# A change to a kernel

A Trainium2 kernel in raw Bass. Each change is traced through the code before it is run; then its result is given, and at the end why.

## The inputs

From the reference program:

~~~python
kernel_name = 'mk_xattn_seq_d2_seqx_r8_737aa5'
~~~

The reference program's inputs, by name, type and shape:

~~~text
x: float32 [16, 128, 256]
ctx_2048: float32 [16, 128, 256]
mask_Bx1xSxS2_ff0: float32 [16, 1, 128, 128]
L0_xattn_Wq: float32 [256, 256]
L0_xattn_bq: float32 [256]
L0_xattn_Wk: float32 [256, 64]
L0_xattn_bk: float32 [64]
L0_xattn_Wv: float32 [256, 64]
L0_xattn_bv: float32 [64]
L0_xattn_Wo: float32 [256, 256]
L0_xattn_bo: float32 [256]
L0_xattn_gamma: float32 [256]
L0_xattn_beta: float32 [256]
L1_xattn_Wq: float32 [256, 256]
L1_xattn_bq: float32 [256]
L1_xattn_Wk: float32 [256, 64]
L1_xattn_bk: float32 [64]
L1_xattn_Wv: float32 [256, 64]
L1_xattn_bv: float32 [64]
L1_xattn_Wo: float32 [256, 256]
L1_xattn_bo: float32 [256]
L1_xattn_gamma: float32 [256]
L1_xattn_beta: float32 [256]
~~~

## The kernel

This version passes the check below. Parts that the changes do not touch are left out, as marked.

~~~python
from contextlib import ExitStack
import concourse.bass as bass
import numpy as np
from concourse import mybir
F32 = mybir.dt.float32
BF16 = mybir.dt.bfloat16
I32 = mybir.dt.int32
ALU = mybir.AluOpType
ACT = mybir.ActivationFunctionType
AX = mybir.AxisListType
P = 128
LAYERS, BATCH, L, S, D = 2, 16, 128, 128, 256
HEADS, KV, HD = 32, 8, 8
GROUP = HEADS // KV
KT = D // P
UNITS = LAYERS * BATCH
PARTS = 3
TERM_ROWS = PARTS * HD * PARTS
MAX_ROW = TERM_ROWS
STACK_ROWS = MAX_ROW + PARTS
RING = 4
STRIPS, PAIR = 4, 2
STRIP = 32
V_COLS = PAIR * (STRIPS * STRIP + HD)
KVD = KV * HD
SCALE = float(HD) ** -0.5
EPS = 1e-6
TWO_ONES = float(np.array([0x3F803F80], np.uint32).view(np.float32)[0])
HALF = GROUP * L // 2
CONTEXT_LOADS = (((0, 1), None), ((1, 2), None), ((2, 5), None), ((5, 8), 0), ((8, 11), 1), ((11, 16), 3))
X_T_LOADS = (((0, 1), None), ((1, 2), None), ((2, 4), None), ((4, 8), 1), ((8, 12), 4), ((12, 16), 7))
X_LOADS = (((0, 2), 1), ((2, 5), 2), ((5, 8), 4), ((8, 12), 6), ((12, 16), 9))
ROWS_PHASE, W_O_PHASE, LATER_W_PHASE = 0, 2, 10
KV_PLAN = {0: ((2, 2, 2), (3, 4, 4), (4, 6, 6)), 1: ((5, 2, 2), (6, 4, 4), (7, 6, 6)),
           2: ((8, 2, 2), (9, 4, 4), (10, 6, 6))}
K_PLAN = {(t, slot): b for t, plan in KV_PLAN.items() for b, slot, _ in plan}
V_PLAN = {(t, slot): b for t, plan in KV_PLAN.items() for b, _, slot in plan}
for n, late in enumerate(range(11, BATCH)):
    K_PLAN[4 + 2 * n, 4] = late
    V_PLAN[5 + 2 * n, 4] = late
O_BANK_PHASES = 2
CLEARED = (0, 4, 8, 16)
LAST_PHASE = UNITS + 4
def live(u):
    return 0 <= u < UNITS
def first_layer(u):
    return 0 <= u < BATCH
def need(engine, sem, count):
    if count > 0:
        engine.wait_ge(sem, count)
def group_of(loads, b):
    return next(n for n, ((low, high), _) in enumerate(loads) if low <= b < high)
def q_reads(u):
    return max(4 * u - 2, 0)
def projected(plan, t, slot):
    return 2 + sum((at, s) < (t, slot) for at, s in plan)
def cross_attention(nc, x, x_t, c_t, mask, w_q, w_kv, w_o, b_q, b_k, b_v, rows, out):
    with ExitStack() as ctx:
        def sb(name, shape, dt):
            return ctx.enter_context(nc.sbuf_tensor(name, shape, dt))
        def sem(name):
            return ctx.enter_context(nc.semaphore(name))
        q_scratch = nc.dram_tensor("q_scratch", (UNITS, PARTS, P, KT * L), BF16).ap()
        k_scratch = nc.dram_tensor("k_scratch", (BATCH, LAYERS, HD, PARTS, KV * S), BF16).ap()
        x_sb = sb("x_sb", [P, BATCH, D], F32)
        xT_sb = sb("xT_sb", [P, BATCH, KT, L], F32)
        cT_sb = sb("cT_sb", [P, BATCH, KT, S], F32)
# ... lines 68 to 70 left out
        wo_sb = sb("wo_sb", [P, LAYERS, KT, D], F32)
        bq_sb = sb("bq_sb", [P, LAYERS, KT], F32)
        bq_scaled = sb("bq_scaled", [P, LAYERS, KT], F32)
        bk_sb = sb("bk_sb", [LAYERS * KVD, 1], F32)
        bv_sb = sb("bv_sb", [P, LAYERS, KVD], F32)
        rows_sb = sb("rows_sb", [P, LAYERS, 3, D], F32)
        identf = sb("identf", [P, P], F32)
        qT = sb("qT", [P, 2, KT * L], F32)
        kT = sb("kT", [P, 2, S], F32)
        q_rest = sb("q_rest", [P, KT * L], F32)
        k_rest = sb("k_rest", [P, S], F32)
        head_q_rest = sb("head_q_rest", [P, L], F32)
        head_k_rest = sb("head_k_rest", [P, S], F32)
        q_parts = sb("q_parts", [P, 2, PARTS, KT * L], BF16)
        k_parts = sb("k_parts", [P, 2, PARTS, S], BF16)
        q_stack = sb("q_stack", [P, RING, HEADS, L], BF16)
        k_stack = sb("k_stack", [P, RING, KV, S], BF16)
        row_max = sb("row_max", [P, 2, HEADS], F32)
# ... lines 89 to 91 left out
        v_ones = sb("v_ones", [P, LAYERS, BATCH, V_COLS], F32)
        probs = sb("probs", [P, 2, KV, GROUP * L], F32)
# ... lines 94 to 96 left out
        attnT = sb("attnT", [P, KT, L], F32)
# ... lines 98 to 110 left out
        def bank(name):
            return ctx.enter_context(nc.psum_tensor(name, [P, 512], F32))
        s_bank = [bank("s_bank0"), bank("s_bank1")]
        t_bank = [bank("t_bank0"), bank("t_bank1")]
        oT_bank = bank("oT_bank")
        o_bank = bank("o_bank")
        qk_bank = bank("qk_bank")
        misc_bank = bank("misc_bank")
        weights_loaded = sem("weights_loaded")
        kv_weights_loaded = sem("kv_weights_loaded")
        biases_loaded = sem("biases_loaded")
        bv_loaded = sem("bv_loaded")
        rows_loaded = sem("rows_loaded")
        wo_loaded = sem("wo_loaded")
# ... lines 125 to 131 left out
        v_padded = sem("v_padded")
        v_padded_later = sem("v_padded_later")
        bias_scaled = sem("bias_scaled")
# ... lines 135 to 141 left out
        k_read = sem("k_read")
        v_ready = sem("v_ready")
        head_q_split = sem("head_q_split")
        head_k_split = sem("head_k_split")
        q_split = sem("q_split")
        k_split = sem("k_split")
        q_stored = [sem("q_stored0"), sem("q_stored1")]
        k_stored = [sem("k_stored0"), sem("k_stored1")]
        q_loaded = sem("q_loaded")
        k_loaded = sem("k_loaded")
        scores_ready = sem("scores_ready")
# ... lines 153 to 158 left out
        exp_done = sem("exp_done")
        oT_ready = sem("oT_ready")
        oT_copied = sem("oT_copied")
# ... lines 162 to 165 left out
        attnT_copied = sem("attnT_copied")
        proj_ready = sem("proj_ready")
# ... lines 168 to 174 left out
        NORM_STEPS = 4
        SPLIT_STEPS = 3
        MAX_STEPS = 4
        def wait_k_split(engine, b):
            if b == 0:
                engine.wait_ge(head_k_split, SPLIT_STEPS)
            else:
                engine.wait_ge(k_split, SPLIT_STEPS * b)
        block = ctx.enter_context(nc.Block())
        @block.sync
        def _(sp):
            def load_context(n):
                (low, high), _ = CONTEXT_LOADS[n]
                sp.dma_start(cT_sb[:, low:high], c_t.rearrange("p (b k) l -> p b k l", b=BATCH)[:, low:high]
                             ).then_inc(context_loaded[n], 16)
            def load_x_t(n):
                (low, high), _ = X_T_LOADS[n]
                sp.dma_start(xT_sb[:, low:high], x_t.rearrange("p (b k) l -> p b k l", b=BATCH)[:, low:high]
                             ).then_inc(x_t_loaded[n], 16)
# ... lines 194 to 196 left out
            def store_q(u):
                if u == 0:
                    sp.wait_ge(head_q_split, 2 + SPLIT_STEPS)
                sp.wait_ge(q_split, SPLIT_STEPS * (u + 1))
                sp.dma_start(q_scratch[u].rearrange("a p n -> p a n"), q_parts[:, u % 2]).then_inc(q_stored[u % 2], 16)
            def store_k(b):
                wait_k_split(sp, b)
                for part in range(PARTS):
                    sp.dma_start(k_scratch[b, :, :, part].rearrange("a d (h s) -> (a d) h s", h=KV),
                                 k_parts[:, b % 2, part]).then_inc(k_stored[b % 2], 16)
            def load_q(u):
                need(sp, scoresT_ready, KV * (u - RING + 1))
                sp.wait_ge(q_stored[u % 2], 16 * (u // 2 + 1))
                need(sp, q_loaded, 16 * u)
                sp.dma_start(q_stack[0:TERM_ROWS, u % RING].rearrange("p h l -> p (h l)"),
                             q_scratch[u].rearrange("a (d h) n -> (a d) (h n)", d=HD).unsqueeze(1)
                             .broadcast_to([PARTS * HD, PARTS, HEADS * L])).then_inc(q_loaded, 16)
            def load_k(u):
                b, layer = u % BATCH, u // BATCH
                if layer == 0:
                    sp.wait_ge(k_stored[b % 2], 16 * PARTS * (b // 2 + 1))
                if u == 0:
                    sp.wait_ge(k_padded, 1)
                need(sp, k_loaded, 16 * u)
                sp.dma_start(k_stack[0:TERM_ROWS, u % RING].rearrange("p h s -> p (h s)"),
                             k_scratch[b, layer].rearrange("d a n -> (d a) n").partition_broadcast(PARTS)
                             ).then_inc(k_loaded, 16)
            def load_max(u):
                sp.wait_ge(max_split, MAX_STEPS * (u + 1))
                need(sp, max_loaded, 16 * u)
                sp.dma_start(q_stack[MAX_ROW:STACK_ROWS, u % RING],
                             max_parts[:, u % 2].rearrange("p (o l) -> p o l", o=1)).then_inc(max_loaded, 16)
            def head():
                sp.dma_start(wq_sb[:, 0], w_q[0].rearrange("(k p) n -> p k n", p=P)).then_inc(weights_loaded, 16)
                load_x_t(0)
                sp.dma_start(wkv_sb[:].rearrange("p k a n -> p k (a n)"),
                             w_kv.rearrange("(k p) n -> p k n", p=P)).then_inc(kv_weights_loaded, 16)
                load_context(0)
                load_x_t(1)
                load_context(1)
                store_q(0)
                store_k(0)
                load_q(0)
                load_k(0)
                load_context(2)
                load_x_t(2)
                store_q(1)
                store_k(1)
            def phase(t):
                if live(t + 1):
                    load_q(t + 1)
                    load_k(t + 1)
                u = t - 5
                if live(u) and not first_layer(u):
                    sp.wait_ge(affine_step, 2 * (u + 1))
                    sp.dma_start(out[u - BATCH], x_sb[:, u - BATCH]).then_inc(y_left, 16)
                if live(t - 1):
                    load_max(t - 1)
                for n, (_, at) in enumerate(CONTEXT_LOADS):
                    if at == t:
                        load_context(n)
                for n, (_, at) in enumerate(X_T_LOADS):
                    if at == t:
                        load_x_t(n)
                if t == ROWS_PHASE:
                    sp.dma_start(rows_sb[:].rearrange("p a r n -> p (a r n)"),
                                 rows.partition_broadcast(P)).then_inc(rows_loaded, 16)
                for n, (_, at) in enumerate(X_LOADS):
                    if at == t:
                        load_x(n)
                if t == W_O_PHASE:
                    sp.dma_start(wo_sb[:, 0], w_o[0].rearrange("(k p) n -> p k n", p=P)).then_inc(wo_loaded, 16)
                if t == LATER_W_PHASE:
                    sp.dma_start(wq_sb[:, 1], w_q[1].rearrange("(k p) n -> p k n", p=P)).then_inc(later_weights_loaded, 16)
                    sp.dma_start(wo_sb[:, 1], w_o[1].rearrange("(k p) n -> p k n", p=P)).then_inc(later_weights_loaded, 16)
                if live(t + 2):
                    store_q(t + 2)
                for slot in range(KV):
                    if (t, slot) in K_PLAN:
                        store_k(K_PLAN[t, slot])
            head()
            for t in range(LAST_PHASE + 1):
                phase(t)
            sp.wait_ge(y_left, 16 * BATCH)
            for n in range(2):
                sp.wait_ge(q_stored[n], 16 * UNITS // 2)
                sp.wait_ge(k_stored[n], 16 * PARTS * BATCH // 2)
        @block.gpsimd
        def _(pool):
            def split(f, rest, parts, step, done):
                need(pool, step, done)
                nc.gpsimd.tensor_tensor(rest, f, parts[0], ALU.subtract).then_inc(step, 1)
                nc.gpsimd.tensor_tensor(parts[1], f, parts[0], ALU.subtract).then_inc(step, 1)
                pool.wait_ge(step, done + 2)
                nc.gpsimd.tensor_tensor(parts[2], rest, parts[1], ALU.subtract).then_inc(step, 1)
            def split_q(u):
                pool.wait_ge(q_read, q_reads(u + 1))
                n = L if u == 0 else KT * L
                split(qT[:, u % 2, 0:n], q_rest[:, 0:n], [q_parts[:, u % 2, a, 0:n] for a in range(PARTS)],
                      q_split, SPLIT_STEPS * u)
            def split_k(b):
                pool.wait_ge(k_read, 2 * (b + 1))
                split(kT[:, b % 2], k_rest[:], [k_parts[:, b % 2, a] for a in range(PARTS)],
                      k_split, SPLIT_STEPS * (b - 1))
            def split_max(u):
                parts, done = max_parts[:, u % 2], MAX_STEPS * u
                pool.wait_ge(max_negated, u + 1)
                need(pool, max_loaded, 16 * (u - 1))
                nc.gpsimd.tensor_copy(parts, max_neg[:]).then_inc(max_split, 1)
# ... lines 306 to 327 left out
            def affine(u):
                layer, b = u // BATCH, u % BATCH
                pool.wait_ge(norm_step, NORM_STEPS * (u + 1))
                nc.gpsimd.tensor_tensor(scaled[:], normed[:], rows_sb[:, layer, 1], ALU.mult).then_inc(affine_step, 1)
                pool.wait_ge(affine_step, 2 * u + 1)
                pool.wait_ge(x_bo_ready, u + 1)
                nc.gpsimd.tensor_tensor(x_sb[:, b], scaled[:], rows_sb[:, layer, 2], ALU.add).then_inc(affine_step, 1)
            def clear_values(low, high, done):
                flat = v_ones[:, :, low:high]
                nc.gpsimd.memset(flat, 0.0).then_inc(v_padded_later, 1)
                pool.wait_ge(v_padded_later, done + 1)
                for layer in range(LAYERS):
                    for a in range(PAIR):
                        first = a * STRIPS * STRIP + PAIR * HD + a
                        nc.gpsimd.memset(v_ones[:, layer, low:high, first:first + 3 * STRIP + 1:STRIP], 1.0
                                         ).then_inc(v_padded_later, 1)
            def head():
                nc.gpsimd.memset(identf[:], 0.0).then_inc(ident_step, 1)
                nc.gpsimd.memset(minus_half[:], -0.5)
                pool.wait_ge(ident_step, 1)
                nc.gpsimd.affine_select(out=identf[:], in_=identf[:], compare_op=ALU.not_equal, fill=1.0, base=0,
                                        pattern=[[-1, P]], channel_multiplier=1).then_inc(ident_step, 1)
                split_q(0)
                clear_values(CLEARED[1], CLEARED[2], 0)
                pool.wait_ge(mask_step, 2)
                nc.gpsimd.partition_all_reduce(mask_any[:], mask_top[:], P, bass.bass_isa.ReduceOp.max
                                               ).then_inc(mask_reduced, 1)
                split_q(1)
                split_k(1)
                clear_values(CLEARED[2], CLEARED[3], 1 + LAYERS * PAIR)
            def phase(t):
                if live(t - 5):
                    affine(t - 5)
                if live(t - 1):
                    split_max(t - 1)
                if live(t - 4):
                    inverse_deviation(t - 4)
                if live(t - 3):
                    add_bias(t - 3)
                if live(t + 2):
                    split_q(t + 2)
                for slot in range(KV):
                    if (t, slot) in K_PLAN:
                        split_k(K_PLAN[t, slot])
# ... lines 372 to 375 left out
        def _(act):
            def exp(u, kv):
                act.wait_ge(scoresT_ready, KV * u + kv + 1)
                if kv == 0:
                    need(act, oT_ready, u - 1)
                nc.scalar.activation(probs[:, u % 2, kv], t_bank[kv % 2][:], ACT.Exp).then_inc(exp_done, 1)
            def read_q(u, k, bank):
                layer = u // BATCH
                act.wait_ge(q_projected, 1 if u == 0 else 2 * (u + 1))
                if k == 0 and u >= 2:
                    act.wait_ge(q_split, SPLIT_STEPS * (u - 1))
                    act.wait_ge(q_stored[u % 2], 16 * (u // 2))
                    if u == 2:
                        act.wait_ge(head_q_split, 2 + SPLIT_STEPS)
                for q in (qT[:, u % 2, k * L:(k + 1) * L], q_parts[:, u % 2, 0, k * L:(k + 1) * L]):
                    nc.scalar.activation(q, bank[:, k * L:(k + 1) * L], ACT.Identity,
                                         bias=bq_scaled[:, layer, k:k + 1], scale=SCALE).then_inc(q_read, 1)
            def read_k(b, source):
                act.wait_ge(k_projected, b + 1)
                if b >= 2:
                    wait_k_split(act, b - 2)
                    act.wait_ge(k_stored[b % 2], 16 * PARTS * (b // 2))
                for k in (kT[:, b % 2], k_parts[:, b % 2, 0]):
                    nc.scalar.activation(k, source[:, 0:S], ACT.Identity, bias=bk_sb[:, 0:1]).then_inc(k_read, 1)
            def copy_oT(u):
                act.wait_ge(oT_ready, u + 1)
                need(act, o_ready, u)
                nc.scalar.activation(oT_sb[:], oT_bank[:], ACT.Copy).then_inc(oT_copied, 1)
            def copy_attnT(u):
                act.wait_ge(attnT_ready, u + 1)
                need(act, proj_ready, u)
                nc.scalar.activation(attnT[:], o_bank[:, 0:D].rearrange("p (k l) -> p k l", k=KT),
                                     ACT.Copy).then_inc(attnT_copied, 1)
            def copy_yT(u):
                act.wait_ge(yT_ready, u + 1)
                nc.scalar.activation(xT_sb[:, u], qk_bank[:, 0:D].rearrange("p (k l) -> p k l", k=KT),
                                     ACT.Copy).then_inc(yT_copied, 1)
            def head():
                act.dma_start(bq_sb[:], b_q).then_inc(biases_loaded, 16)
                act.dma_start(bk_sb[:], b_k).then_inc(biases_loaded, 16)
                for n in range(2):
                    low, high = n * BATCH // 2, (n + 1) * BATCH // 2
                    act.dma_start(mask_sb[:, low:high], mask[low:high].rearrange("b o l s -> l (b o) s")
                                  ).then_inc(mask_loaded[n], 16)
                act.dma_start(bv_sb[:].rearrange("p a n -> p (a n)"), b_v.partition_broadcast(P)).then_inc(bv_loaded, 16)
                act.wait_ge(biases_loaded, 32)
                nc.scalar.activation(bq_scaled[:], bq_sb[:], ACT.Copy, scale=SCALE).then_inc(bias_scaled, 1)
                act.wait_ge(bias_scaled, 1)
                read_q(0, 0, t_bank[0])
                read_k(0, qk_bank)
                read_q(1, 0, o_bank)
                read_q(1, 1, o_bank)
                read_k(1, oT_bank)
            def phase(t):
                def slot(kv):
                    if live(t - 2):
                        exp(t - 2, kv)
                    if kv == 0 and first_layer(t - 5):
                        copy_yT(t - 5)
                    if kv == 2 and live(t - 3):
                        copy_oT(t - 3)
                    if kv in (3, 4) and live(t + 2):
                        read_q(t + 2, kv - 3, qk_bank)
                    if kv == 5 and live(t - 3):
                        copy_attnT(t - 3)
                    if (t, kv) in K_PLAN:
                        read_k(K_PLAN[t, kv], o_bank if t <= O_BANK_PHASES else misc_bank)
                for kv in range(KV):
                    slot(kv)
            head()
# ... lines 446 to 448 left out
        def _(dve):
            def maximum(u, kv):
                dve.wait_ge(scores_ready, KV * u + kv + 1)
                if kv == 0:
                    need(dve, maxT_ready, u - 1)
                nc.vector.tensor_reduce(row_max[:, u % 2, GROUP * kv:GROUP * (kv + 1)],
                                        s_bank[kv % 2][:].rearrange("p (g s) -> p g s", g=GROUP),
                                        AX.X, ALU.max).then_inc(max_done, 1)
            def negate_max(u):
                dve.wait_ge(maxT_ready, u + 1)
                need(dve, max_split, MAX_STEPS * u)
                nc.vector.tensor_scalar(max_neg[:], misc_bank[0:PARTS * HEADS, 0:L], -1.0, None,
                                        ALU.mult).then_inc(max_negated, 1)
            def normalise(u):
                o = o_bank[:].rearrange("p (n c) -> p n c", c=STRIP)
                dve.wait_ge(o_ready, u + 1)
                nc.vector.reciprocal(recip[:], o[:, :, PAIR * HD:PAIR * (HD + 1)]).then_inc(recip_done, 1)
                dve.wait_ge(recip_done, u + 1)
                need(dve, attnT_ready, u)
                nc.vector.tensor_tensor(attn[:].rearrange("p (n a d) -> p n a d", a=PAIR, d=HD),
                                        o[:, :, 0:PAIR * HD].rearrange("p n (a d) -> p n a d", a=PAIR),
                                        recip[:].unsqueeze(3).broadcast_to([P, 16, PAIR, HD]),
                                        ALU.mult).then_inc(o_normed, 1)
            def add_input(u):
                dve.wait_ge(proj_ready, u + 1)
                dve.wait_ge(x_bo_ready, u + 1)
                need(dve, norm_step, NORM_STEPS * u)
                nc.vector.tensor_tensor(z[:], o_bank[:, 0:D], x_bo[:, u % 2], ALU.add).then_inc(norm_step, 1)
            def moments(u):
                done = NORM_STEPS * u
                dve.wait_ge(norm_step, done + 1)
                nc.vector.bn_stats(stats[:], z[:]).then_inc(norm_step, 1)
                dve.wait_ge(norm_step, done + 2)
                nc.vector.bn_aggr(mean_var[:], stats[:]).then_inc(norm_step, 1)
            def standardise(u):
                dve.wait_ge(rstd_step, 2 * (u + 1))
                need(dve, affine_step, 2 * u - 1)
                nc.vector.tensor_scalar(normed[:], z[:], mean_var[:, 0:1], rstd[:, 0:1],
                                        ALU.subtract, ALU.mult).then_inc(norm_step, 1)
            def values(b, source):
                dve.wait_ge(v_projected, b + 1)
                if b == CLEARED[1]:
                    dve.wait_ge(v_padded_later, 1 + LAYERS * PAIR)
                if b == CLEARED[2]:
                    dve.wait_ge(v_padded_later, 2 * (1 + LAYERS * PAIR))
                for layer in range(LAYERS):
                    to = v_ones[:, layer, b].rearrange("p (a x) -> p a x", a=PAIR)[:, :, 0:STRIPS * STRIP]
                    nc.vector.tensor_tensor(
                        to.rearrange("p a (j c) -> p a j c", c=STRIP)[:, :, :, 0:HD],
                        source[:, layer * KVD:(layer + 1) * KVD].rearrange("p (a j d) -> p a j d", a=PAIR, d=HD),
                        bv_sb[:, layer].rearrange("p (a j d) -> p a j d", a=PAIR, d=HD),
                        ALU.add).then_inc(v_ready, 1)
            def clear_values():
                nc.vector.memset(v_ones[:, :, CLEARED[0]:CLEARED[1]], 0.0).then_inc(v_padded, 1)
                dve.wait_ge(v_padded, 1)
                for layer in range(LAYERS):
                    for a in range(PAIR):
                        first = a * STRIPS * STRIP + PAIR * HD + a
                        nc.vector.memset(v_ones[:, layer, CLEARED[0]:CLEARED[1], first:first + 3 * STRIP + 1:STRIP], 1.0
                                         ).then_inc(v_padded, 1)
# ... lines 509 to 522 left out
            def head_key():
                parts = [k_parts[:, 0, a] for a in range(PARTS)]
                dve.wait_ge(k_read, 2)
                nc.vector.tensor_tensor(head_k_rest[:], kT[:, 0], parts[0], ALU.subtract).then_inc(head_k_split, 1)
                nc.vector.tensor_tensor(parts[1], kT[:, 0], parts[0], ALU.subtract).then_inc(head_k_split, 1)
                dve.wait_ge(head_k_split, 2)
                nc.vector.tensor_tensor(parts[2], head_k_rest[:], parts[1], ALU.subtract).then_inc(head_k_split, 1)
            def head():
                nc.vector.memset(k_stack[64:96].rearrange("p r h l -> p (r h l)").bitcast(F32), TWO_ONES
                                 ).then_inc(k_padded, 1)
                clear_values()
                head_query()
                head_key()
                dve.wait_ge(bv_loaded, 16)
                dve.wait_ge(v_padded, 1 + LAYERS * PAIR)
                values(0, misc_bank)
                for n in range(2):
                    dve.wait_ge(mask_loaded[n], 16)
                    nc.vector.tensor_reduce(mask_top[:, n:n + 1], mask_sb[:, n * BATCH // 2:(n + 1) * BATCH // 2],
                                            AX.XY, ALU.max, apply_absolute_value=True).then_inc(mask_step, 1)
                values(1, s_bank[1])
                dve.wait_ge(mask_reduced, 1)
                nc.vector.tensor_tensor(mask_most[:], mask_any[:, 0:1], mask_any[:, 1:2], ALU.max).then_inc(mask_step, 1)
                dve.wait_ge(mask_step, 3)
                nc.vector.tensor_scalar(no_mask_flag[:], mask_most[:], 0.0, None, ALU.is_equal).then_inc(flag_ready, 1)
            def phase(t):
                def slot(kv):
                    if live(t):
                        maximum(t, kv)
                    if kv == 1 and live(t - 1):
                        negate_max(t - 1)
                    if kv == 2 and live(t - 4):
                        add_input(t - 4)
                    if kv == 3 and live(t - 4):
                        moments(t - 4)
                    if kv == 4 and live(t - 3):
                        normalise(t - 3)
                    if kv == 6 and live(t - 4):
                        standardise(t - 4)
                    if (t, kv - 1) in V_PLAN:
                        values(V_PLAN[t, kv - 1], misc_bank)
                for kv in range(KV):
                    slot(kv)
# ... lines 566 to 569 left out
        def _(pe):
            def scores(u, kv, masked):
                n, r = KV * u + kv, u % RING
                if kv == 0:
                    pe.wait_ge(q_loaded, 16 * (u + 1))
                    pe.wait_ge(k_loaded, 16 * (u + 1))
                if n == 1:
                    pe.wait_ge(v_ready, 2 * LAYERS)
                need(pe, max_done, n - 1)
                for g in range(GROUP):
# ... lines 580 to 607 left out
            def key(b, bank):
                for k in range(KT):
                    mm = nc.tensor.matmul(bank[:, 0:S], wkv_sb[:, k, 0], cT_sb[:, b, k],
                                          start=(k == 0), stop=(k == KT - 1))
                mm.then_inc(k_projected, 1)
# ... lines 613 to 617 left out
            def project_q(u, n):
                layer, b = u // BATCH, u % BATCH
                if n == 0:
                    if u > 2:
                        pe.wait_ge(q_read, q_reads(u))
                    need(pe, yT_copied, min(u - 6, BATCH))
                    if u == BATCH:
                        pe.wait_ge(later_weights_loaded, 32)
                    if layer == 0:
                        pe.wait_ge(x_t_loaded[group_of(X_T_LOADS, b)], 16)
                    else:
                        pe.wait_ge(yT_copied, b + 1)
                    if u == 2:
                        pe.wait_ge(k_read, 2)
                query(u, n, qk_bank, n == 0)
            def project_k(b, t):
# ... lines 634 to 637 left out
                    key(b, o_bank)
                else:
                    pe.wait_ge(max_negated, t)
                    pe.wait_ge(v_ready, LAYERS * projected(V_PLAN, t, 4))
                    key(b, misc_bank)
            def project_v(b, t, slot):
                need(pe, max_negated, t)
                if t > O_BANK_PHASES:
                    pe.wait_ge(k_read, 2 * projected(K_PLAN, t, slot))
                pe.wait_ge(v_ready, LAYERS * b)
                value(b, misc_bank)
            def transpose_max(u):
                pe.wait_ge(max_done, KV * (u + 1))
                need(pe, max_negated, u)
                pe.wait_ge(k_read, 2 * projected(K_PLAN, u + 1, 0))
                pe.wait_ge(v_ready, LAYERS * projected(V_PLAN, u + 1, 0))
                for a in range(PARTS):
                    mm = nc.tensor.matmul(misc_bank[a * HEADS:(a + 1) * HEADS, 0:L], row_max[:, u % 2], identf[:],
                                          start=True, stop=True)
                mm.then_inc(maxT_ready, 1)
            def probs_v(u, a, half):
                if half == 0:
                    pe.wait_ge(exp_done, KV * u + STRIPS * (a + 1))
                    if a == 0:
                        need(pe, oT_copied, u)
                        if u == 0:
                            pe.wait_ge(k_read, 4)
                        if first_layer(u):
                            pe.wait_ge(v_ready, LAYERS * (u + 1))
                columns = slice(half * HALF, (half + 1) * HALF)
                for j in range(STRIPS):
                    kv = a * STRIPS + j
                    mm = nc.tensor.matmul(oT_bank[STRIP * j:STRIP * (j + 1), columns],
                                          v_ones[:, u // BATCH, u % BATCH, kv * STRIP:(kv + 1) * STRIP],
                                          probs[:, u % 2, kv, columns], start=(a == 0 and half == 0), stop=(a == PAIR - 1),
                                          skip_group_check=True)
                if a == PAIR - 1 and half == 1:
                    mm.then_inc(oT_ready, 1)
            def transpose_o(u):
                pe.wait_ge(oT_copied, u + 1)
                need(pe, norm_step, NORM_STEPS * (u - 1) + 1)
                pe.wait_ge(k_read, 2 * projected(K_PLAN, O_BANK_PHASES + 1, 0))
                for g in range(GROUP):
                    mm = nc.tensor.transpose(o_bank[:, g * P:(g + 1) * P], oT_sb[:, g * L:(g + 1) * L], identf[:])
                mm.then_inc(o_ready, 1)
            def transpose_attn(u):
                pe.wait_ge(o_normed, u + 1)
                for k in range(KT):
                    mm = nc.tensor.transpose(o_bank[:, k * L:(k + 1) * L], attn[:, k * P:(k + 1) * P], identf[:])
                mm.then_inc(attnT_ready, 1)
            def project_out(u, k):
                if k == 0:
                    pe.wait_ge(attnT_copied, u + 1)
                    if u == 0:
                        pe.wait_ge(wo_loaded, 16)
                mm = nc.tensor.matmul(o_bank[:, 0:D], attnT[:, k], wo_sb[:, u // BATCH, k],
                                      start=(k == 0), stop=(k == KT - 1))
                if k == KT - 1:
                    mm.then_inc(proj_ready, 1)
            def transpose_y(u):
                pe.wait_ge(affine_step, 2 * (u + 1))
                pe.wait_ge(q_read, q_reads(u + 7))
                for k in range(KT):
                    mm = nc.tensor.transpose(qk_bank[:, k * L:(k + 1) * L], x_sb[:, u, k * P:(k + 1) * P], identf[:])
                mm.then_inc(yT_ready, 1)
            def head():
                pe.wait_ge(weights_loaded, 16)
                pe.wait_ge(x_t_loaded[0], 16)
                for n in range(KT):
                    query(0, n, t_bank[n], True)
                pe.wait_ge(kv_weights_loaded, 16)
                pe.wait_ge(context_loaded[0], 16)
                key(0, qk_bank)
                value(0, misc_bank)
                pe.wait_ge(x_t_loaded[1], 16)
                for n in range(KT):
                    query(1, n, o_bank, n == 0)
                pe.wait_ge(context_loaded[1], 16)
                key(1, oT_bank)
                value(1, s_bank[1])
            def phase(t, masked):
                def slot(kv):
                    if live(t):
                        scores(t, kv, masked)
                    if live(t - 2):
                        scoresT(t - 2, kv, masked)
                    if (t, kv) in K_PLAN:
                        project_k(K_PLAN[t, kv], t)
                    if (t, kv) in V_PLAN:
                        project_v(V_PLAN[t, kv], t, kv)
                slot(0)
                if live(t - 4):
                    project_out(t - 4, 1)
                if first_layer(t - 5):
                    transpose_y(t - 5)
                slot(1)
                if live(t - 1):
                    transpose_max(t - 1)
                if live(t - 3):
                    probs_v(t - 3, 1, 0)
                slot(2)
                if live(t - 3):
                    probs_v(t - 3, 1, 1)
                if live(t + 2):
                    project_q(t + 2, 0)
                slot(3)
                if live(t + 2):
                    project_q(t + 2, 1)
                if live(t - 3):
                    transpose_o(t - 3)
                slot(4)
                slot(5)
                if live(t - 3):
                    transpose_attn(t - 3)
                slot(6)
                if live(t - 2):
                    probs_v(t - 2, 0, 0)
                slot(7)
                if live(t - 2):
                    probs_v(t - 2, 0, 1)
                if live(t - 3):
                    project_out(t - 3, 0)
            head()
            pe.wait_ge(ident_step, 2)
            pe.wait_ge(flag_ready, 1)
# ... lines 763 to 769 left out
def kernel(**inputs):
    import concourse.bacc as bacc
    from concourse.bass_utils import run_bass_kernel_spmd
    def both(name):
        return [np.asarray(inputs[f"L{n}_xattn_{name}"]) for n in range(LAYERS)]
# ... lines 775 to 778 left out
    def features_first(a):
        return a.reshape(BATCH, L, KT, P).transpose(3, 0, 2, 1).reshape(P, BATCH * KT, L)
# ... lines 781 to 795 left out
    args = [nc.dram_tensor(name, a.shape, mybir.dt.from_np(a.dtype), kind="ExternalInput").ap()
            for name, a in arrays.items()]
    result = nc.dram_tensor("result", (BATCH, L, D), F32, kind="ExternalOutput").ap()
    cross_attention(nc, *args, result)
    done = run_bass_kernel_spmd(nc, [arrays], core_ids=[0])
    return done.results[0]["result"]
~~~

## The check

Each version is built for the chip and then run in the instruction-level simulator with its race detector on. The run must end, and the outputs must be finite and agree with the reference within bounds. A version can fail by a data race, a semaphore race, a deadlock, NaN or inf, wrong values, a read of memory that it has not written, or a refusal by the build. The simulator fills memory that was never written with NaN and refuses most reads of bytes that still belong to an earlier tile.

## Change 1, to the kernel above

~~~diff
--- before.py
+++ after.py
@@ -18,7 +18,7 @@
 TERM_ROWS = PARTS * HD * PARTS
 MAX_ROW = TERM_ROWS
 STACK_ROWS = MAX_ROW + PARTS
-RING = 4
+RING, KEY_RING, PARTS_RING = 4, 3, 8
 STRIPS, PAIR = 4, 2
 STRIP = 32
 V_COLS = PAIR * (STRIPS * STRIP + HD)
@@ -26,20 +26,21 @@
 SCALE = float(HD) ** -0.5
 EPS = 1e-6
 TWO_ONES = float(np.array([0x3F803F80], np.uint32).view(np.float32)[0])
-HALF = GROUP * L // 2
 CONTEXT_LOADS = (((0, 1), None), ((1, 2), None), ((2, 5), None), ((5, 8), 0), ((8, 11), 1), ((11, 16), 3))
 X_T_LOADS = (((0, 1), None), ((1, 2), None), ((2, 4), None), ((4, 8), 1), ((8, 12), 4), ((12, 16), 7))
 X_LOADS = (((0, 2), 1), ((2, 5), 2), ((5, 8), 4), ((8, 12), 6), ((12, 16), 9))
 ROWS_PHASE, W_O_PHASE, LATER_W_PHASE = 0, 2, 10
+K_SLOT, V_SLOT = 3, 5
 KV_PLAN = {0: ((2, 2, 2), (3, 4, 4), (4, 6, 6)), 1: ((5, 2, 2), (6, 4, 4), (7, 6, 6)),
            2: ((8, 2, 2), (9, 4, 4), (10, 6, 6))}
 K_PLAN = {(t, slot): b for t, plan in KV_PLAN.items() for b, slot, _ in plan}
 V_PLAN = {(t, slot): b for t, plan in KV_PLAN.items() for b, _, slot in plan}
 for n, late in enumerate(range(11, BATCH)):
-    K_PLAN[4 + 2 * n, 4] = late
-    V_PLAN[5 + 2 * n, 4] = late
+    K_PLAN[4 + 2 * n, K_SLOT] = late
+    V_PLAN[5 + 2 * n, V_SLOT] = late
 O_BANK_PHASES = 2
-CLEARED = (0, 4, 8, 16)
+CLEARED = (0, 4, 8, 12, 16)
+CLEAR_STEPS = 1 + LAYERS * PAIR
 LAST_PHASE = UNITS + 4
 def live(u):
     return 0 <= u < UNITS
@@ -61,7 +62,7 @@
         def sem(name):
             return ctx.enter_context(nc.semaphore(name))
         q_scratch = nc.dram_tensor("q_scratch", (UNITS, PARTS, P, KT * L), BF16).ap()
-        k_scratch = nc.dram_tensor("k_scratch", (BATCH, LAYERS, HD, PARTS, KV * S), BF16).ap()
+        k_scratch = nc.dram_tensor("k_scratch", (BATCH, PARTS, LAYERS, HD, KV * S), BF16).ap()
         x_sb = sb("x_sb", [P, BATCH, D], F32)
         xT_sb = sb("xT_sb", [P, BATCH, KT, L], F32)
         cT_sb = sb("cT_sb", [P, BATCH, KT, S], F32)
@@ -76,13 +77,13 @@
         rows_sb = sb("rows_sb", [P, LAYERS, 3, D], F32)
         identf = sb("identf", [P, P], F32)
         qT = sb("qT", [P, 2, KT * L], F32)
-        kT = sb("kT", [P, 2, S], F32)
+        kT = sb("kT", [P, KEY_RING, S], F32)
         q_rest = sb("q_rest", [P, KT * L], F32)
         k_rest = sb("k_rest", [P, S], F32)
         head_q_rest = sb("head_q_rest", [P, L], F32)
         head_k_rest = sb("head_k_rest", [P, S], F32)
         q_parts = sb("q_parts", [P, 2, PARTS, KT * L], BF16)
-        k_parts = sb("k_parts", [P, 2, PARTS, S], BF16)
+        k_parts = sb("k_parts", [P, PARTS_RING, PARTS, S], BF16)
         q_stack = sb("q_stack", [P, RING, HEADS, L], BF16)
         k_stack = sb("k_stack", [P, RING, KV, S], BF16)
         row_max = sb("row_max", [P, 2, HEADS], F32)
@@ -201,9 +202,8 @@
                 sp.dma_start(q_scratch[u].rearrange("a p n -> p a n"), q_parts[:, u % 2]).then_inc(q_stored[u % 2], 16)
             def store_k(b):
                 wait_k_split(sp, b)
-                for part in range(PARTS):
-                    sp.dma_start(k_scratch[b, :, :, part].rearrange("a d (h s) -> (a d) h s", h=KV),
-                                 k_parts[:, b % 2, part]).then_inc(k_stored[b % 2], 16)
+                sp.dma_start(k_scratch[b].rearrange("c a d (h s) -> (a d h) c s", h=KV), k_parts[:, b % PARTS_RING]
+                             ).then_inc(k_stored[b % 2], 16)
             def load_q(u):
                 need(sp, scoresT_ready, KV * (u - RING + 1))
                 sp.wait_ge(q_stored[u % 2], 16 * (u // 2 + 1))
@@ -214,13 +214,13 @@
             def load_k(u):
                 b, layer = u % BATCH, u // BATCH
                 if layer == 0:
-                    sp.wait_ge(k_stored[b % 2], 16 * PARTS * (b // 2 + 1))
+                    sp.wait_ge(k_stored[b % 2], 16 * (b // 2 + 1))
                 if u == 0:
                     sp.wait_ge(k_padded, 1)
-                need(sp, k_loaded, 16 * u)
-                sp.dma_start(k_stack[0:TERM_ROWS, u % RING].rearrange("p h s -> p (h s)"),
-                             k_scratch[b, layer].rearrange("d a n -> (d a) n").partition_broadcast(PARTS)
-                             ).then_inc(k_loaded, 16)
+                need(sp, k_loaded, 16 * PARTS * u)
+                for part in range(PARTS):
+                    sp.dma_start(k_stack[part * HD * PARTS:(part + 1) * HD * PARTS, u % RING].rearrange("p h s -> p (h s)"),
+                                 k_scratch[b, :, layer].rearrange("c d n -> d c n")).then_inc(k_loaded, 16)
             def load_max(u):
                 sp.wait_ge(max_split, MAX_STEPS * (u + 1))
                 need(sp, max_loaded, 16 * u)
@@ -234,6 +234,7 @@
                 load_context(0)
                 load_x_t(1)
                 load_context(1)
+                sp.dma_start(bv_sb[:].rearrange("p a n -> p (a n)"), b_v.partition_broadcast(P)).then_inc(bv_loaded, 16)
                 store_q(0)
                 store_k(0)
                 load_q(0)
@@ -280,7 +281,7 @@
             sp.wait_ge(y_left, 16 * BATCH)
             for n in range(2):
                 sp.wait_ge(q_stored[n], 16 * UNITS // 2)
-                sp.wait_ge(k_stored[n], 16 * PARTS * BATCH // 2)
+                sp.wait_ge(k_stored[n], 16 * BATCH // 2)
         @block.gpsimd
         def _(pool):
             def split(f, rest, parts, step, done):
@@ -296,7 +297,7 @@
                       q_split, SPLIT_STEPS * u)
             def split_k(b):
                 pool.wait_ge(k_read, 2 * (b + 1))
-                split(kT[:, b % 2], k_rest[:], [k_parts[:, b % 2, a] for a in range(PARTS)],
+                split(kT[:, b % KEY_RING], k_rest[:], [k_parts[:, b % PARTS_RING, a] for a in range(PARTS)],
                       k_split, SPLIT_STEPS * (b - 1))
             def split_max(u):
                 parts, done = max_parts[:, u % 2], MAX_STEPS * u
@@ -332,10 +333,10 @@
                 pool.wait_ge(affine_step, 2 * u + 1)
                 pool.wait_ge(x_bo_ready, u + 1)
                 nc.gpsimd.tensor_tensor(x_sb[:, b], scaled[:], rows_sb[:, layer, 2], ALU.add).then_inc(affine_step, 1)
-            def clear_values(low, high, done):
-                flat = v_ones[:, :, low:high]
-                nc.gpsimd.memset(flat, 0.0).then_inc(v_padded_later, 1)
-                pool.wait_ge(v_padded_later, done + 1)
+            def clear_values(n):
+                low, high = CLEARED[n + 1:n + 3]
+                nc.gpsimd.memset(v_ones[:, :, low:high], 0.0).then_inc(v_padded_later, 1)
+                pool.wait_ge(v_padded_later, n * CLEAR_STEPS + 1)
                 for layer in range(LAYERS):
                     for a in range(PAIR):
                         first = a * STRIPS * STRIP + PAIR * HD + a
@@ -347,14 +348,15 @@
                 pool.wait_ge(ident_step, 1)
                 nc.gpsimd.affine_select(out=identf[:], in_=identf[:], compare_op=ALU.not_equal, fill=1.0, base=0,
                                         pattern=[[-1, P]], channel_multiplier=1).then_inc(ident_step, 1)
+                clear_values(0)
+                clear_values(1)
                 split_q(0)
-                clear_values(CLEARED[1], CLEARED[2], 0)
                 pool.wait_ge(mask_step, 2)
                 nc.gpsimd.partition_all_reduce(mask_any[:], mask_top[:], P, bass.bass_isa.ReduceOp.max
                                                ).then_inc(mask_reduced, 1)
                 split_q(1)
                 split_k(1)
-                clear_values(CLEARED[2], CLEARED[3], 1 + LAYERS * PAIR)
+                clear_values(2)
             def phase(t):
                 if live(t - 5):
                     affine(t - 5)
@@ -392,10 +394,11 @@
                                          bias=bq_scaled[:, layer, k:k + 1], scale=SCALE).then_inc(q_read, 1)
             def read_k(b, source):
                 act.wait_ge(k_projected, b + 1)
-                if b >= 2:
-                    wait_k_split(act, b - 2)
-                    act.wait_ge(k_stored[b % 2], 16 * PARTS * (b // 2))
-                for k in (kT[:, b % 2], k_parts[:, b % 2, 0]):
+                if b >= KEY_RING:
+                    wait_k_split(act, b - KEY_RING)
+                if b >= PARTS_RING:
+                    act.wait_ge(k_stored[b % 2], 16 * ((b - PARTS_RING) // 2 + 1))
+                for k in (kT[:, b % KEY_RING], k_parts[:, b % PARTS_RING, 0]):
                     nc.scalar.activation(k, source[:, 0:S], ACT.Identity, bias=bk_sb[:, 0:1]).then_inc(k_read, 1)
             def copy_oT(u):
                 act.wait_ge(oT_ready, u + 1)
@@ -413,13 +416,12 @@
             def head():
                 act.dma_start(bq_sb[:], b_q).then_inc(biases_loaded, 16)
                 act.dma_start(bk_sb[:], b_k).then_inc(biases_loaded, 16)
+                act.wait_ge(biases_loaded, 32)
+                nc.scalar.activation(bq_scaled[:], bq_sb[:], ACT.Copy, scale=SCALE).then_inc(bias_scaled, 1)
                 for n in range(2):
                     low, high = n * BATCH // 2, (n + 1) * BATCH // 2
                     act.dma_start(mask_sb[:, low:high], mask[low:high].rearrange("b o l s -> l (b o) s")
                                   ).then_inc(mask_loaded[n], 16)
-                act.dma_start(bv_sb[:].rearrange("p a n -> p (a n)"), b_v.partition_broadcast(P)).then_inc(bv_loaded, 16)
-                act.wait_ge(biases_loaded, 32)
-                nc.scalar.activation(bq_scaled[:], bq_sb[:], ACT.Copy, scale=SCALE).then_inc(bias_scaled, 1)
                 act.wait_ge(bias_scaled, 1)
                 read_q(0, 0, t_bank[0])
                 read_k(0, qk_bank)
@@ -430,16 +432,19 @@
                 def slot(kv):
                     if live(t - 2):
                         exp(t - 2, kv)
-                    if kv == 0 and first_layer(t - 5):
+                    if kv == 1 and first_layer(t - 5):
                         copy_yT(t - 5)
                     if kv == 2 and live(t - 3):
                         copy_oT(t - 3)
-                    if kv in (3, 4) and live(t + 2):
-                        read_q(t + 2, kv - 3, qk_bank)
-                    if kv == 5 and live(t - 3):
+                    if kv in (4, 5) and live(t + 2):
+                        read_q(t + 2, kv - 4, qk_bank)
+                    if kv == 6 and live(t - 3):
                         copy_attnT(t - 3)
-                    if (t, kv) in K_PLAN:
-                        read_k(K_PLAN[t, kv], o_bank if t <= O_BANK_PHASES else misc_bank)
+                    if t <= O_BANK_PHASES:
+                        if (t, kv) in K_PLAN:
+                            read_k(K_PLAN[t, kv], o_bank)
+                    elif kv == KV - 1 and (t, K_SLOT) in K_PLAN:
+                        read_k(K_PLAN[t, K_SLOT], misc_bank)
                 for kv in range(KV):
                     slot(kv)
             head()
@@ -487,10 +492,9 @@
                                         ALU.subtract, ALU.mult).then_inc(norm_step, 1)
             def values(b, source):
                 dve.wait_ge(v_projected, b + 1)
-                if b == CLEARED[1]:
-                    dve.wait_ge(v_padded_later, 1 + LAYERS * PAIR)
-                if b == CLEARED[2]:
-                    dve.wait_ge(v_padded_later, 2 * (1 + LAYERS * PAIR))
+                for n in range(3):
+                    if b == CLEARED[n + 1]:
+                        dve.wait_ge(v_padded_later, (n + 1) * CLEAR_STEPS)
                 for layer in range(LAYERS):
                     to = v_ones[:, layer, b].rearrange("p (a x) -> p a x", a=PAIR)[:, :, 0:STRIPS * STRIP]
                     nc.vector.tensor_tensor(
@@ -534,7 +538,7 @@
                 head_query()
                 head_key()
                 dve.wait_ge(bv_loaded, 16)
-                dve.wait_ge(v_padded, 1 + LAYERS * PAIR)
+                dve.wait_ge(v_padded, CLEAR_STEPS)
                 values(0, misc_bank)
                 for n in range(2):
                     dve.wait_ge(mask_loaded[n], 16)
@@ -547,16 +551,16 @@
                 nc.vector.tensor_scalar(no_mask_flag[:], mask_most[:], 0.0, None, ALU.is_equal).then_inc(flag_ready, 1)
             def phase(t):
                 def slot(kv):
+                    if kv == 5 and live(t - 3):
+                        normalise(t - 3)
                     if live(t):
                         maximum(t, kv)
                     if kv == 1 and live(t - 1):
                         negate_max(t - 1)
+                    if kv == 1 and live(t - 4):
+                        add_input(t - 4)
                     if kv == 2 and live(t - 4):
-                        add_input(t - 4)
-                    if kv == 3 and live(t - 4):
                         moments(t - 4)
-                    if kv == 4 and live(t - 3):
-                        normalise(t - 3)
                     if kv == 6 and live(t - 4):
                         standardise(t - 4)
                     if (t, kv - 1) in V_PLAN:
@@ -572,7 +576,7 @@
                 n, r = KV * u + kv, u % RING
                 if kv == 0:
                     pe.wait_ge(q_loaded, 16 * (u + 1))
-                    pe.wait_ge(k_loaded, 16 * (u + 1))
+                    pe.wait_ge(k_loaded, 16 * PARTS * (u + 1))
                 if n == 1:
                     pe.wait_ge(v_ready, 2 * LAYERS)
                 need(pe, max_done, n - 1)
@@ -638,7 +642,7 @@
                     key(b, o_bank)
                 else:
                     pe.wait_ge(max_negated, t)
-                    pe.wait_ge(v_ready, LAYERS * projected(V_PLAN, t, 4))
+                    pe.wait_ge(v_ready, LAYERS * projected(V_PLAN, t, K_SLOT))
                     key(b, misc_bank)
             def project_v(b, t, slot):
                 need(pe, max_negated, t)
@@ -655,23 +659,20 @@
                     mm = nc.tensor.matmul(misc_bank[a * HEADS:(a + 1) * HEADS, 0:L], row_max[:, u % 2], identf[:],
                                           start=True, stop=True)
                 mm.then_inc(maxT_ready, 1)
-            def probs_v(u, a, half):
-                if half == 0:
-                    pe.wait_ge(exp_done, KV * u + STRIPS * (a + 1))
-                    if a == 0:
-                        need(pe, oT_copied, u)
-                        if u == 0:
-                            pe.wait_ge(k_read, 4)
-                        if first_layer(u):
-                            pe.wait_ge(v_ready, LAYERS * (u + 1))
-                columns = slice(half * HALF, (half + 1) * HALF)
+            def probs_v(u, a):
+                pe.wait_ge(exp_done, KV * u + STRIPS * (a + 1))
+                if a == 0:
+                    need(pe, oT_copied, u)
+                    if u == 0:
+                        pe.wait_ge(k_read, 4)
+                    if first_layer(u):
+                        pe.wait_ge(v_ready, LAYERS * (u + 1))
                 for j in range(STRIPS):
                     kv = a * STRIPS + j
-                    mm = nc.tensor.matmul(oT_bank[STRIP * j:STRIP * (j + 1), columns],
+                    mm = nc.tensor.matmul(oT_bank[STRIP * j:STRIP * (j + 1)],
                                           v_ones[:, u // BATCH, u % BATCH, kv * STRIP:(kv + 1) * STRIP],
-                                          probs[:, u % 2, kv, columns], start=(a == 0 and half == 0), stop=(a == PAIR - 1),
-                                          skip_group_check=True)
-                if a == PAIR - 1 and half == 1:
+                                          probs[:, u % 2, kv], start=(a == 0), stop=(a == PAIR - 1))
+                if a == PAIR - 1:
                     mm.then_inc(oT_ready, 1)
             def transpose_o(u):
                 pe.wait_ge(oT_copied, u + 1)
@@ -685,15 +686,14 @@
                 for k in range(KT):
                     mm = nc.tensor.transpose(o_bank[:, k * L:(k + 1) * L], attn[:, k * P:(k + 1) * P], identf[:])
                 mm.then_inc(attnT_ready, 1)
-            def project_out(u, k):
-                if k == 0:
-                    pe.wait_ge(attnT_copied, u + 1)
-                    if u == 0:
-                        pe.wait_ge(wo_loaded, 16)
-                mm = nc.tensor.matmul(o_bank[:, 0:D], attnT[:, k], wo_sb[:, u // BATCH, k],
-                                      start=(k == 0), stop=(k == KT - 1))
-                if k == KT - 1:
-                    mm.then_inc(proj_ready, 1)
+            def project_out(u):
+                pe.wait_ge(attnT_copied, u + 1)
+                if u == 0:
+                    pe.wait_ge(wo_loaded, 16)
+                for k in range(KT):
+                    mm = nc.tensor.matmul(o_bank[:, 0:D], attnT[:, k], wo_sb[:, u // BATCH, k],
+                                          start=(k == 0), stop=(k == KT - 1))
+                mm.then_inc(proj_ready, 1)
             def transpose_y(u):
                 pe.wait_ge(affine_step, 2 * (u + 1))
                 pe.wait_ge(q_read, q_reads(u + 7))
@@ -726,37 +726,31 @@
                     if (t, kv) in V_PLAN:
                         project_v(V_PLAN[t, kv], t, kv)
                 slot(0)
-                if live(t - 4):
-                    project_out(t - 4, 1)
                 if first_layer(t - 5):
                     transpose_y(t - 5)
+                if live(t - 4):
+                    project_out(t - 4)
                 slot(1)
                 if live(t - 1):
                     transpose_max(t - 1)
                 if live(t - 3):
-                    probs_v(t - 3, 1, 0)
+                    probs_v(t - 3, 1)
                 slot(2)
-                if live(t - 3):
-                    probs_v(t - 3, 1, 1)
                 if live(t + 2):
                     project_q(t + 2, 0)
                 slot(3)
                 if live(t + 2):
                     project_q(t + 2, 1)
+                slot(4)
                 if live(t - 3):
                     transpose_o(t - 3)
-                slot(4)
                 slot(5)
+                slot(6)
+                if live(t - 2):
+                    probs_v(t - 2, 0)
                 if live(t - 3):
                     transpose_attn(t - 3)
-                slot(6)
-                if live(t - 2):
-                    probs_v(t - 2, 0, 0)
                 slot(7)
-                if live(t - 2):
-                    probs_v(t - 2, 0, 1)
-                if live(t - 3):
-                    project_out(t - 3, 0)
             head()
             pe.wait_ge(ident_step, 2)
             pe.wait_ge(flag_ready, 1)
~~~

### Trace

1. The hunks in diff order.
- Constants: KEY_RING 3 and PARTS_RING 8 added, HALF dropped, K_SLOT 3 and V_SLOT 5 for late batches, CLEARED gains 12, CLEAR_STEPS = 5.
- k_scratch: the parts axis moves in front of layers. kT has 3 slots, k_parts has 8.
- store_k: one DMA instead of three, +16 on k_stored[b % 2]. load_k: three DMAs, +48 on k_loaded.
- b_v load moves from the ACT queue to the SP queue. Final wait on k_stored rescaled.
- Pool: split_k indices; clear_values in three pieces, two of them before split_q(0).
- ACT: read_k waits and indices; bq_scaled before the mask loads; copy_yT at slot 1, read_q at 4 and 5, copy_attnT at 6, late read_k at slot 7.
- DVE: values waits; normalise before maximum 5, add_input at slot 1, moments at slot 2.
- PE: k_loaded count; probs_v whole width; project_out in one piece; transpose_o after slot 4, transpose_attn after slot 6.

2. Space. k_parts grows by 6·3·128·2 = 4608 bytes per partition, kT by 512. Some allocations are left out, so no total can be formed. The large printed ones (x_sb, xT_sb, cT_sb 16 KiB each, q_stack 32, k_stack 8, probs 32, v_ones 34) take 154 KiB of about 208 KiB, so the rest likely fits.

3. Store layout. `k_scratch[b].rearrange("c a d (h s) -> (a d h) c s")` gives row stride S and count 2·8·8 = 128, with c as the middle dimension. The source `k_parts[:, b % PARTS_RING]` is [128, 3, 128]. Partition (a, d, h) matches the old `(a d) h s` order. The values land in the right places.

4. Load layout. `k_scratch[b, :, layer].rearrange("c d n -> d c n")` is 8×3×1024 into 24 rows, so row = 3d + c. The old `(d a)` row was 3d + a, repeated three times. The three parts write rows 0–23, 24–47 and 48–71. Rows 72–74 keep the ones of the DVE memset, and load_k(0) waits `k_padded`. Source and destination differ in rank, as in load_q, whose element counts also match.

5. k_loaded. `need(sp, k_loaded, 16 * PARTS * u)` completes the earlier load first, and PE waits for 48(u + 1), the full sum. No partial mixture can meet it.

6. k_parts and kT reuse. read_k(3) waits for k_split of batch 0 through head_k_split 3, read_k(4) for k_split ≥ 3. kT slot 0 or 1 is then free. For k_parts, b = 8 takes slot 0 and waits k_stored[0] ≥ 16. The bytes of batches 0 to 7 never share a slot.

7. k_stored counts. The removed wait was `act.wait_ge(k_stored[b % 2], 16 * PARTS * (b // 2))` for every b ≥ 2. Did it also keep two stores on one semaphore from being in flight together? For b = 4 it demanded 96, both store 0 and store 2 complete, before read_k(4), hence before split_k(4) and store_k(4). In the new code only `if b >= PARTS_RING` waits, so b = 2 to 7 have none.

8. SP order by hand. Head: store_k(0), load_k(0) (waits k_stored[0] ≥ 16), store_k(1). Phase 0: load_q(1), load_k(1) (waits k_stored[1] ≥ 16), then store_k(2), store_k(3), store_k(4) from K_PLAN slots 2, 4, 6. Phase 1: load_k(2) waits `k_stored[0] ≥ 16 * (2 // 2 + 1)` = 32.
When that wait stands, semaphore k_stored[0] has 16 from store 0, and two issued DMAs, store 2 and store 4, each bring 16 more. The target 32 is meant to be store 2 alone.

9. Could anything else make store 2 finish before store 4 is issued? Between them SP runs store_k(3), whose wait is k_split ≥ 9, and then waits k_split ≥ 12. k_split(4) follows k_read 10. read_k(4) waits k_projected 5 and k_split ≥ 3. In the printed Pool, ACT and DVE lines, no wait before read_k(8) names k_stored. load_k(2), the consumer, comes after store_k(4) in SP order. project_k is partly left out, but k_stored appears in no printed PE line.
The Trainium skill's DMA page states that DMA completion is not FIFO per issuing engine, and that with two DMAs in flight on one semaphore the later one's early engine increments can fill the count. So 32 may be reached with, say, 10 increments of store 2 and 6 of store 4.

10. Consequence. load_k(2) would then read k_scratch[2] with some rows unwritten. Waits of like form stand elsewhere: load_k(3) in phase 2 waits k_stored[1] ≥ 32, with stores 3, 5 and 7 already issued. read_k(10) waits 32 on k_stored[0] beside stores 4 and 6, though load_k(2)'s wait precedes it only on SP. Whether these waits too can be met by different increments is left open.

11. Contrast with q_stored: read_q(u) still waits `q_stored[u % 2], 16 * (u // 2)`, so store u−2 completes before store u. That pair stays clean. Likewise max_loaded and q_loaded are waited before each reissue.

12. misc_bank for late keys. At t = 4 PE writes key 11 at slot 3 and ACT reads it in slot 7. transpose_max(4), in phase 5, waits k_read 2·projected(K_PLAN, 5, 0), which counts that entry. The values at t = 5 slot 5 are read by DVE in slot 6, after negate_max. transpose_max(5) waits v_ready including them.

13. o_bank chain in phase t: project_out(t−4) after slot 0, add_input in DVE slot 1, transpose_o(t−3) after slot 4 with norm_step 4(t−4)+1, normalise before maximum 5, transpose_attn after o_normed, copy_attnT in ACT slot 6, project_out next phase after attnT_copied. For deadlock, ACT slot 6 waits on PE work that needs only exp 3 (through probs_v(t−2, 0)) and DVE slot 5. No cycle is seen.

14. qk_bank: transpose_y(t−5) waits q_reads(t+2); copy_yT at slot 1; project_q needs yT_copied t−4; read_q in slots 4 and 5 comes after both project_q calls. transpose_y(t−4) next phase waits those reads. Closed.

15. probs_v: four strips write separate quadrants over all 512 columns, `start=(a == 0)`. Each start clears only its own quadrant's bits, and 512 fp32 is one bank. Closed.

16. clear_values: waits 5, 10, 15 for b = 4, 8, 12 match 1 + 4 increments per piece. Writes to 4–16 and DVE's 0–4 are disjoint.

17. Weighing. Layouts, rings, banks and phase order hold as far as printed. The fault is the k_stored wait of load_k(2): two stores in flight on one semaphore with an intermediate target. It exists on every build, independent of timing, for a detector that looks at ordering. Its data consequence, an unordered read of k_scratch, is the second way it could be named. The forecast is a semaphore race.

Verdict before the run: it fails with a semaphore race (chance of passing: 8 in 100).

### Result

The version failed with a semaphore race.

~~~text
SemaphoreRace: SP (I-99) waits for semaphore $146 k_stored0 >= 32, which can be met by SP (I-90) (incremented it to 32) and also by SP (I-94) (incremented it to 48): on hardware the wait may pass after either.
~~~

## Trying a fix

Steps 7 to 10 found this: `load_k(2)` is I-99, waiting for `k_stored0` >= 32; `store_k(2)` is I-90, reaching 32, and `store_k(4)` is I-94, reaching 48. One semaphore per `PARTS_RING` slot separates the in-flight stores, keeping the deep ring.

~~~diff
--- before.py
+++ after.py
@@ -148,5 +148,5 @@
         k_split = sem("k_split")
         q_stored = [sem("q_stored0"), sem("q_stored1")]
-        k_stored = [sem("k_stored0"), sem("k_stored1")]
+        k_stored = [sem(f"k_stored{n}") for n in range(PARTS_RING)]
         q_loaded = sem("q_loaded")
         k_loaded = sem("k_loaded")
@@ -204,5 +204,5 @@
                 wait_k_split(sp, b)
                 sp.dma_start(k_scratch[b].rearrange("c a d (h s) -> (a d h) c s", h=KV), k_parts[:, b % PARTS_RING]
-                             ).then_inc(k_stored[b % 2], 16)
+                             ).then_inc(k_stored[b % PARTS_RING], 16)
             def load_q(u):
                 need(sp, scoresT_ready, KV * (u - RING + 1))
@@ -215,5 +215,5 @@
                 b, layer = u % BATCH, u // BATCH
                 if layer == 0:
-                    sp.wait_ge(k_stored[b % 2], 16 * (b // 2 + 1))
+                    sp.wait_ge(k_stored[b % PARTS_RING], 16 * (b // PARTS_RING + 1))
                 if u == 0:
                     sp.wait_ge(k_padded, 1)
@@ -282,5 +282,6 @@
             for n in range(2):
                 sp.wait_ge(q_stored[n], 16 * UNITS // 2)
-                sp.wait_ge(k_stored[n], 16 * BATCH // 2)
+            for n in range(PARTS_RING):
+                sp.wait_ge(k_stored[n], 16 * BATCH // PARTS_RING)
         @block.gpsimd
         def _(pool):
@@ -398,5 +399,5 @@
                     wait_k_split(act, b - KEY_RING)
                 if b >= PARTS_RING:
-                    act.wait_ge(k_stored[b % 2], 16 * ((b - PARTS_RING) // 2 + 1))
+                    act.wait_ge(k_stored[b % PARTS_RING], 16 * (b // PARTS_RING))
                 for k in (kT[:, b % KEY_RING], k_parts[:, b % PARTS_RING, 0]):
                     nc.scalar.activation(k, source[:, 0:S], ACT.Identity, bias=bk_sb[:, 0:1]).then_inc(k_read, 1)
~~~

Each semaphore now receives 16 from batch b and 16 from b + 8. `read_k(b + 8)` waits for the first 16 before the split that `store_k(b + 8)` awaits, so two stores never overlap on one semaphore. The final count is 32 on each of eight. Six more semaphores are needed, likely within the 256 on the core, of which some are reserved. A fault in the moved bank steps could still have been hidden, but the recounted waits close them, so passing is likely. Chance of passing: 87 in 100.

The patched version passed the check.

The pass confirms the cause and that eight semaphores suffice in the simulator; the patched version was not run on a chip. The patch cures the fault and adds no wait before the end, where two waits on `k_stored` become eight: `read_k` for batches 8 to 15 still waits on the store that used the slot. It gives up six further semaphores and no part of the change. The wait of `load_k(3)` is changed by the same lines. No run tested the hunks singly, so the read and final waits are not proven apart.

## Why change 1 failed

The deciding rule is in the Trainium skill's DMA page: only the full count proves that a DMA has landed, and increments of a later one in flight on the same semaphore can fill it. Before the change, the reuse wait in `read_k` for every b ≥ 2 held the later store back. On a chip the values could come out wrong, since `load_k(2)` could read stale rows of `k_scratch`; this was not run.

The trace in hindsight. The forecast was right, by the true cause: steps 7 to 9 decided it. Step 13 is false in "needs only exp 3 (through probs_v(t−2, 0))": `probs_v` with a = 0 also waits `need(pe, oT_copied, u)`, fed by copy_oT(t−3) in ACT slot 2, and for the first layer `v_ready`; slot(6) with `scoresT`, left out, also precedes `transpose_attn`. Its no-cycle finding thus rested partly on unseen lines. The patched version leaves the layouts, bank order and phase order of steps 3, 4 and 12 to 16 as they were, and passes in the simulator. Step 10 is false in "precedes it only on SP": `scores(2, 0)` waits for `load_k(2)` through `k_loaded`, PE projects key 10 after it, and `read_k(10)` waits for that projection through `k_projected`, so the wait of `load_k(2)` precedes `read_k(10)` on ACT too. That does not make the wait of `load_k(2)` safe, since store 4 is ordered neither after that wait nor after store 2, and its increments can help to meet it.

To carry over. When a ring is deepened and its reuse wait dropped, check whether that wait also kept two DMAs off one semaphore: for a wait on an intermediate multiple of 16 whose counted DMAs the waiter does not already know complete, every later DMA on that semaphore must be ordered after the wait or after the DMAs that the wait counts, or else use another semaphore.
